# A change to a kernel

A Trainium2 kernel in raw Bass. Each change is traced through the code before it is run; then its result is given, and at the end why.

## The inputs

From the reference program:

~~~python
kernel_name = 'mk_xattn_ffn_d1_seqx_r8_fc46c3'
~~~

The reference program's inputs, by name, type and shape:

~~~text
x: float32 [32, 56, 512]
ctx_4096: float32 [32, 1500, 512]
L0_xattn_Wq: float32 [1536, 512]
L0_xattn_Wk: float32 [384, 512]
L0_xattn_Wv: float32 [384, 512]
L0_xattn_Wo: float32 [512, 1536]
L0_ffn_W_gate: float32 [512, 8]
L0_ffn_b_gate: float32 [8]
L0_ffn_W_e: float32 [8, 512, 512]
L0_ffn_b_e: float32 [8, 512]
~~~

## The kernel

This version passes the check below. Parts that the changes do not touch are left out, as marked.

~~~python
from contextlib import ExitStack
import concourse.bass as bass
from concourse import mybir
F32 = mybir.dt.float32
F32R = mybir.dt.float32r
U32 = mybir.dt.uint32
I32 = mybir.dt.int32
ALU = mybir.AluOpType
ACT = mybir.ActivationFunctionType
AX = mybir.AxisListType
P = 128
B, Q, D = 32, 56, 512
S = 1500
H, KV, HD = 16, 4, 96
G = H // KV
E = 8
EPS = 1e-5
SCALE = float(HD) ** -0.5
KT = D // P
ROWS = B * Q
SL = S + Q
GQ = G * Q
KD = KV * HD
HH = H * HD
PIECE = P - HD
KTILES = KD // P
CHUNKS = 3
CS = S // CHUNKS
HALVES_C = 2
KH = KT // HALVES_C
LOADS = CHUNKS * HALVES_C
RAW = 3
VT = 125
VTC = CS // VT
NVT = S // VT
GROUPS = 4
GR = ROWS // GROUPS
RT = 112
GT = GR // RT
MQ = HH // P
MK = MQ + KTILES
NOUT = MK + GT
WQP = HH // KD
OSLOTS, OBANKS = 3, 4
TURN_AFTER = NOUT - 4
HALVES = 2 * KV
HALF = GQ // 2
EDGE = (CHUNKS - 1) * CS
ENDS = (SL - EDGE) // 2
EARLY_PARTS = (CHUNKS - 1) * KV
# ... lines 51 to 53 left out
NU = KV * UNITS
SBANKS = 4
AHEAD = 3
PRING = 4
NPROJ = CHUNKS * KTILES + NVT
NHI = 2 * CHUNKS * KTILES + NVT
OT = ROWS // P
HT = HH // P
WOT = HT // LOADS
CAP = ROWS
# ... lines 64 to 69 stand in the diff
START = 1
TERMS = ((0, 0), (0, 1), (1, 0))
def wait_apart(eng, sem, value, waited):
    eng.wait_ge(sem, value)
    eng.sem_inc(waited, 1)
def f(ap):
    return ap.bitcast(F32)
def load_ctx(sp, stream, io, b, n, first=False):
    if not (first and n < RAW):
        sp.wait_ge(stream["lo"], b * LOADS + n - RAW + 1)
    k = n % HALVES_C * KH
    sp.dma_start(stream["raw"][:, n % RAW], io["ctx"][b, n // HALVES_C, :, k:k + KH, :]).then_inc(stream["loaded"][n % RAW], 16)
def split(pool, stream, b, n, raw, parts):
    wait_apart(pool, stream["loaded"][n % RAW], b * 32 + n // RAW * 16 + 16, stream["waited"])
    hi, lo = parts
    pool.tensor_scalar(hi, raw, 1.0, 0.0, ALU.mult, ALU.add).then_inc(stream["hi"], 1)
    pool.wait_ge(stream["hi"], b * LOADS + n + 1)
    pool.tensor_tensor(lo[:, 0:1], raw[:, 0:1], f(hi[:, 0:1]), ALU.subtract)
    pool.tensor_tensor(lo[:, 1:2], raw[:, 1:2], f(hi[:, 1:2]), ALU.subtract).then_inc(stream["lo"], 1)
def split_ctx(pool, stream, b, n):
    c, k = n // HALVES_C, n % HALVES_C * KH
    split(pool, stream, b, n, stream["raw"][:, n % RAW], [p[:, c, k:k + KH] for p in stream["parts"]])
def load_wo(sp, stream, io, n):
    sp.wait_ge(stream["lo"], B * LOADS + n - RAW + 1)
    raw = stream["raw_full"][:, n % RAW].rearrange("p (t d) -> p t d", d=D)
    sp.dma_start(raw, io["wo"][:, n * WOT:(n + 1) * WOT]).then_inc(stream["loaded"][n % RAW], 16)
def split_wo(pool, stream, n):
    split(pool, stream, B, n, stream["raw_full"][:, n % RAW].rearrange("p (t d) -> p t d", d=D),
          [p[:, n * WOT:(n + 1) * WOT] for p in stream["wo"]])
# ... lines 99 to 107 left out
def spread_inverse(sp, stream, scratch, b, home):
    sp.wait_ge(stream["inverse_stored"], b * 16 + 16)
    sp.dma_start(home[1], scratch["rz"][bass.ds(b, 1)].broadcast_to([HD, H * Q])).then_inc(stream["back_loaded"], 16)
def normalize(pool, stream, b, home):
# ... lines 112 to 114 left out
    pool.tensor_tensor(home[0][:, half:], home[0][:, half:], home[1][:, half:], ALU.mult).then_inc(stream["normalized"], 1)
# ... lines 116 to 119 left out
def load_rows(sp, scratch, t, att, loaded):
    sp.dma_start(att, scratch["att"].rearrange("(k p) r -> p k r", p=P)[:, :, bass.ds(t * P, P)]).then_inc(loaded, 16)
def project(nc, w, stream, io, scratch):
    with ExitStack() as ctx:
        sb = lambda name, shape, dt=F32: ctx.enter_context(nc.sbuf_tensor(name, shape, dt))
        sem = lambda name: ctx.enter_context(nc.semaphore(name))
        w_raw = sb("w_raw", [P, 2, KT, KD])
        wq = [sb(f"wq_{n}", [P, KT, HH], F32R) for n in ("hi", "lo")]
# ... lines 128 to 133 left out
        eps = sb("eps_p", [P, 1])
        ident = sb("ident_p", [P, P])
        xt = [sb(f"xt_{n}", [P, 2, KT, GR], F32R) for n in ("hi", "lo")]
        warm = sb("warm_p", [P, 1])
        out = [sb(f"proj_out_{n}", [P, OSLOTS, GR], F32R) for n in ("hi", "lo")]
        pt = [ctx.enter_context(nc.psum_tensor(f"ps_xt{i}", [P, GR], F32)) for i in range(KT)]
        po = [ctx.enter_context(nc.psum_tensor(f"ps_out{i}", [P, GR], F32)) for i in range(OBANKS)]
        waited = sem("waited_p")
        x_loaded = sem("x_loaded")
        first_loaded = [sem(f"first_rows_loaded{t}") for t in range(GT)]
        w_loaded = [sem(f"w_loaded{i}") for i in range(2)]
        consts = sem("consts_ready")
# ... lines 146 to 159 left out
        with nc.Block() as block:
# ... lines 161 to 290 left out
            def _(pe):
# ... lines 292 to 294 left out
                def turn(g):
                    pe.wait_ge(normed, g * GT + GT)
                    pe.wait_ge(xt_lo, START + g * KT)
                    for k in range(KT):
                        for t in range(GT):
                            mm = pe.transpose(pt[k][:, t * RT:(t + 1) * RT], xn[:, t, k * P:(k + 1) * P], ident[0:RT, 0:RT])
                        mm.then_inc(turned, 1)
                def product(g, n):
                    pe.wait_ge(out_lo, START + bank_free(g, n))
                    last = 3 * KT - 1
                    for j in range(3 * KT):
# ... lines 306 to 308 left out
                        if n < MK:
                            stat = wq[a][:, k, n * P:(n + 1) * P] if n < MQ else w["wk"][a][:, k, (n - MQ) * P:(n - MQ + 1) * P]
                            mm = pe.matmul(po[n % OBANKS][:, :], stat, xt[b][:, g % 2, k, :], start=(j == 0), stop=(j == last))
                        else:
                            t = n - MK
                            mm = pe.matmul(po[n % OBANKS][0:RT, 0:KD], xt[a][:, g % 2, k, t * RT:(t + 1) * RT], w["wv"][b][:, k, :],
                                           start=(j == 0), stop=(j == last))
                    mm.then_inc(out_done, 1)
# ... lines 317 to 336 left out
def value_parts(t):
    first = (CHUNKS - 1) * KTILES
    return (first + max(2 * t - 1, 0), first + 2 * t if 0 < t < READY - 1 else PARTS)
def attend(nc, w, stream, io, scratch):
    with ExitStack() as ctx:
        sb = lambda name, shape, dt=F32: ctx.enter_context(nc.sbuf_tensor(name, shape, dt))
        sem = lambda name: ctx.enter_context(nc.semaphore(name))
        ct = stream["parts"]
        kt = [sb("keys_hi", [HD, KV, SL], F32R), sb("keys_lo", [HD + HALVES, KV, SL], F32R)]
        vt_hi = sb("values_hi", [VT, NVT + 1, KV, HD + 1], F32R)
        vt_lo = sb("values_lo", [VT, NVT + 1, KV, HD], F32R)
        q = [sb("queries_hi", [HD + HALVES, KV * GQ], F32R), sb("queries_lo", [HD, KV * GQ], F32R)]
        pr = sb("probs", [VT, PRING, 2 * GQ])
        prs = [sb(f"probs_{n}", [VT, PRING, 2 * GQ], F32R) for n in ("hi", "lo")]
        mpart = sb("max_parts", [HALF, HALVES, CHUNKS])
        mrow = sb("max_rows", [HALF, P])
        own = sb("own_half", [HALVES, HALVES, HALF])
        ident = sb("ident_a", [HALF, HALF])
# ... lines 355 to 360 stand in the diff
        ctx_lo = stream["lo"]
        qk_loaded, v_loaded = sem("qk_loaded"), sem("v_loaded")
        cleared = sem("ident_cleared")
        consts = sem("consts_ready_a")
        proj_done = sem("proj_done")
# ... lines 366 to 370 left out
        first_loaded = sem("first_rows_loaded")
        o_copied = sem("o_copied")
        stored = stream["stored"]
        normalized, att_stored = stream["normalized"], stream["att_stored"]
        q_d = [s[0:HH].rearrange("(h d) (b q) -> b d h q", d=HD, q=Q) for s in scratch["qk"]]
        k_d = [s[HH:HH + KD].rearrange("(i r) (b q) -> b i r q", r=P, q=Q) for s in scratch["qk"]]
        with nc.Block() as block:
            @block.sync
            def _(sp):
                for s in stored:
                    sp.sem_inc(s, START)
                sp.sem_inc(att_stored, START)
                def load_qk(b):
                    for i in range(2):
                        sp.dma_start(f(q[i][0:HD, :]).rearrange("d (h q) -> d h q", q=Q), q_d[i][b]).then_inc(qk_loaded, 16)
                        rows = k_d[i][b]
                        sp.dma_start(f(kt[i][0:HD, 0:KTILES, S:SL]),
                                     rows[:, 0:HD].rearrange("i r q -> r i q")).then_inc(qk_loaded, 16)
                        for j in range(KTILES):
                            sp.dma_start(f(kt[i][j * PIECE:(j + 1) * PIECE, KTILES, S:SL]),
                                         rows[j, HD:P]).then_inc(qk_loaded, 16)
# ... lines 392 to 394 left out
                def store(b, h):
                    sp.wait_ge(o_copied, START + b * KV + h + 1)
                    c = slice(h * GQ, (h + 1) * GQ)
                    sp.dma_start(scratch["raw_att"][b, :, c], osb[0:HD, h % 2, :]).then_inc(stored[h % 2], 16)
                    sp.dma_start(scratch["z"][bass.ds(b, 1), c], osb[HD:HD + 1, h % 2, :]).then_inc(stored[h % 2], 16)
# ... lines 400 to 409 left out
                sp.wait_ge(consts, 3)
                load_v(0)
                def batch(b, first=False):
                    for n in range(RAW):
                        load_ctx(sp, stream, io, b + 1, n)
                    if not first:
                        bring_back(b - 1)
                    for n in range(RAW, LOADS):
                        load_ctx(sp, stream, io, b + 1, n)
                    for h in range(KV - 1):
                        store(b, h)
                    sp.wait_ge(scores_done, b * NU + NU)
                    load_qk(b + 1)
                    store(b, KV - 1)
                    sp.wait_ge(pv_done, START + b * NU + NU)
                    load_v(b + 1)
                batch(0, first=True)
                with sp.Fori(1, B - 1) as b:
                    batch(b)
# ... lines 429 to 443 stand in the diff
                projections_stored(pool, stream)
                for n, ap in enumerate((f(vt_hi[:, NVT]), f(vt_lo[:, NVT]), mrow[:], ident[:], own[:])):
                    pool.memset(ap, 0.0).then_inc(cleared, 1)
                    pool.wait_ge(cleared, n + 1)
                for n, (ap, value) in enumerate(((kt[1][HD:HD + HALVES], -1.0), (vt_hi[:, 0:NVT, :, HD:HD + 1], 1.0),
                                                 (vt_hi[0:Q, NVT, :, HD:HD + 1], 1.0))):
                    pool.memset(f(ap), value).then_inc(consts, 1)
                    pool.wait_ge(consts, n + 1)
                pool.affine_select(out=ident[:], in_=ident[:], compare_op=ALU.not_equal, fill=1.0, base=0,
                                   pattern=[[-1, HALF]], channel_multiplier=1).then_inc(consts, 1)
                pool.wait_ge(consts, 4)
                pool.affine_select(out=own[:], in_=own[:], compare_op=ALU.not_equal, fill=1.0, base=0,
                                   pattern=[[-1, HALVES], [0, HALF]], channel_multiplier=1).then_inc(consts, 1)
                pool.sem_inc(normalized, START)
                def split_next(b):
                    for n in range(LOADS):
                        if n % HALVES_C == 0:
                            pool.wait_ge(proj_done, (b - 1) * NPROJ + CHUNKS * KTILES + (n // HALVES_C + 1) * VTC)
                        split_ctx(pool, stream, b, n)
                split_next(1)
                with pool.Fori(2, B) as b:
                    normalize(pool, stream, b - 2, home)
# ... lines 466 to 478 stand in the diff
                    act.sem_inc(s, START)
                projections_stored(act, stream)
                def keys(b, c, i):
                    s = slice(c * CS, (c + 1) * CS)
                    n = c * KTILES + i
                    act.wait_ge(proj_done, b * NPROJ + n + 1)
                    act.copy(kt[0][0:HD, i, s], pproj[n % 2][0:HD, 0:CS]).then_inc(proj_hi, 1)
                    act.copy(kt[0][i * PIECE:(i + 1) * PIECE, KTILES, s], pproj[n % 2][HD:P, 0:CS]).then_inc(proj_hi, 1)
                def values(b, t):
                    n = CHUNKS * KTILES + t
                    act.wait_ge(proj_done, b * NPROJ + n + 1)
                    act.copy(vt_hi[:, t, :, 0:HD], pproj[n % 2][0:VT, 0:KD].rearrange("p (h d) -> p h d", d=HD)).then_inc(proj_hi, 1)
                def exp(b, u):
# ... lines 492 to 497 left out
                    if u == 2:
                        act.wait_ge(att_stored, START + b * 16)
# ... lines 500 to 595 left out
            def _(pe):
                pe.sem_inc(pv_done, START)
                def project_keys(b, c, i):
# ... lines 599 to 602 left out
                    for j in range(3 * KT):
                        a, v = TERMS[j % 3]
                        mm = pe.matmul(pproj[n % 2][:, 0:CS], w["wk"][a][:, j // 3, i * P:(i + 1) * P], ct[v][:, c, j // 3, :],
                                       start=(j == 0), stop=(j == 3 * KT - 1))
                    mm.then_inc(proj_done, 1)
                def project_values(b, t, part):
# ... lines 609 to 613 left out
                    for j in range(part * half, part * half + half):
                        a, v = TERMS[j % 3]
                        mm = pe.matmul(pproj[n % 2][0:VT, 0:KD], ct[a][:, t // VTC, j // 3, s], w["wv"][v][:, j // 3, :],
# ... lines 617 to 619 left out
                def max_scores(b, p):
# ... lines 621 to 626 left out
                    for i in range(2):
# ... lines 628 to 631 left out
                        mm = pe.matmul(psc[0:HALF, 2 * (p % 2) + i, 0:s.stop - s.start], q[0][0:HD, h * HALF:(h + 1) * HALF],
# ... lines 633 to 638 left out
                def scores(b, u):
# ... lines 640 to 645 left out
                    for n, t in enumerate(tiles):
# ... lines 647 to 654 left out
                        mm = pe.matmul(o, kt[1][:, h, s], q[0][:, c], start=False, stop=True)
                    mm.then_inc(scores_done, 1)
                def weigh(b, u):
# ... lines 658 to 661 left out
                    if h == 0 and j < UNITS - 1:
                        pe.wait_ge(proj_lo, START + b * NPROJ + CHUNKS * KTILES + 2 * j + 2)
                    if j == 0 and h >= 2:
                        pe.wait_ge(o_copied, START + b * KV + h - 1)
                    tiles = (2 * j, 2 * j + 1) if j < UNITS - 1 else (NVT,)
                    for n, t in enumerate(tiles):
                        c = slice(n * GQ, (n + 1) * GQ)
                        o = pav[0:HD + 1, h % 2, 0:GQ]
                        hi, lo = (x[:, u % PRING, c] for x in prs)
                        pe.matmul(o, vt_hi[:, t, h], hi, start=(t == 0), stop=False)
                        pe.matmul(pav[0:HD, h % 2, 0:GQ], vt_lo[:, t, h], hi, start=False, stop=False)
                        mm = pe.matmul(o, vt_hi[:, t, h], lo, start=False, stop=(t == NVT))
                    mm.then_inc(pv_done, 1)
                with pe.Fori(0, B) as b:
# ... lines 676 to 695 left out
                        weigh(b, u)
def combine(nc, stream, early, io, scratch):
    with ExitStack() as ctx:
# ... lines 699 to 725 stand in the diff
        pt = ctx.enter_context(nc.psum_tensor("ps_t", [P, KT, P], F32))
        pg = ctx.enter_context(nc.psum_tensor("ps_g", [P, E], F32))
        pr = ctx.enter_context(nc.psum_tensor("ps_rank", [P, E], F32))
        loaded = [sem(f"rows_loaded{i}") for i in range(2)]
        x_loaded = [sem(f"x_rows_loaded{i}") for i in range(2)]
        small_loaded, consts = sem("small_loaded"), sem("consts_g")
# ... lines 732 to 736 left out
        logits_ready, top_ready, index_ready = sem("logits_ready"), sem("top_ready"), sem("index_ready")
        index_f_ready, sel_ready, tot_ready = sem("index_f_ready"), sem("sel_ready"), sem("tot_ready")
        turned, xt_done, g_done = sem("turned_g"), sem("xt_ready"), sem("gate_logits")
        ranked, place_ready, each_ready, spot_ready, placed = (sem(n) for n in ("ranked", "place_ready", "each_ready", "spot_ready", "placed"))
        cum_ready, cleared, scattered = early["cum_ready"], sem("ids_cleared"), early["scattered"]
# ... lines 742 to 746 left out
        b_loaded, b_hi, b_lo, b_moved = sem("be_loaded"), sem("be_hi_ready"), sem("be_lo_ready"), early["b_moved"]
        be_raw, be, be_lo = stream["raw_full"][0:E, 2, 0:D], early["be"], stream["raw_full"][32:32 + E, 2, 0:D]
        x_v = io["x"].rearrange("(t r) d -> t r d", r=P)
        with nc.Block() as block:
            @block.sync
            def _(sp):
                def load(t):
                    load_rows(sp, scratch, t, att[t % 2], loaded[t % 2])
                def load_x(t):
                    sp.dma_start(x[:, t % 2], x_v[t]).then_inc(x_loaded[t % 2], 16)
                def load_expert(e):
                    if e >= 2:
                        sp.wait_ge(e_lo, e - 1)
                    sp.dma_start(w_raw[:, e % 2], io["we"][:, e, 0:EARLY_W]).then_inc(e_loaded[e % 2], 16)
                def store_rows(t):
                    sp.wait_ge(x1_done, t + 1)
                    sp.dma_start(scratch["x1"][t], x1[:, t % 2]).then_inc(x1_stored[t % 2], 16)
                    sp.wait_ge(normed, t + 1)
                    sp.dma_start(scratch["xn"][t * P:(t + 1) * P], xn[:]).then_inc(xn_stored, 16)
                load(1)
                load_x(0)
                for s in stream["stored"]:
# ... lines 769 to 775 stand in the diff
                spread_inverse(sp, stream, scratch, B - 1, home)
                sp.wait_ge(consts, 9)
                sp.dma_start(scratch["ids"].rearrange("(j p) c -> j (p c)", p=P), zeros[:]).then_inc(cleared, 16)
                for t in range(OT):
                    if t + 2 < OT:
                        if t > 0:
                            sp.wait_ge(a_lo, START + t)
                        if t + 2 == OT - 1:
                            sp.wait_ge(stream["att_stored"], START + B * 16)
                        load(t + 2)
                    if t > 0:
                        store_rows(t - 1)
                    if t == 0:
# ... lines 789 to 796 stand in the diff
                            load_late(sp, early, io, e)
                    if t + 2 < OT:
                        sp.wait_ge(x1_done, t + 1)
                        load_x(t + 2)
                store_rows(OT - 1)
                for s in range(2):
                    sp.wait_ge(x1_stored[s], 16 * OT // 2)
# ... lines 804 to 818 stand in the diff
                normalize(pool, stream, B - 1, home)
                def split_expert(e):
                    raw, (hi, lo) = w_raw[:, e % 2], (p[:, e] for p in early["parts"])
                    wait_apart(pool, e_loaded[e % 2], 16 * (e // 2) + 16, waited_pool)
                    pool.tensor_scalar(hi, raw, 1.0, 0.0, ALU.mult, ALU.add).then_inc(e_hi, 1)
                    pool.wait_ge(e_hi, e + 1)
                    n = EARLY_W // LO_PIECES
                    for i in range(LO_PIECES):
                        c = slice(i * n, (i + 1) * n)
                        op = pool.tensor_tensor(lo[:, c], raw[:, c], f(hi[:, c]), ALU.subtract)
                    op.then_inc(e_lo, 1)
                def scatter(t):
                    pool.wait_ge(placed, t + 1)
# ... lines 832 to 845 stand in the diff
                    act.wait_ge(loaded[t % 2], (t + t % 2) // 2 * 16)
                    act.wait_ge(o_done, START + t - 1)
                    act.copy(ats[0][t % 2], att[t % 2]).then_inc(a_hi, 1)
                def deviation(t):
                    act.wait_ge(aggregated, t + 1)
                    act.activation(std[:], mv[:, 1:2], ACT.Sqrt, bias=eps[:]).then_inc(std_done, 1)
                def turn(t):
                    act.wait_ge(turned, START + t + 1)
                    if t > 0:
                        act.wait_ge(g_done, t)
                    act.copy(xt[:], pt[:]).then_inc(xt_done, 1)
                act.sem_inc(a_hi, 1)
# ... lines 858 to 864 stand in the diff
                        split(t + 2)
                    turn(t)
                act.wait_ge(o_done, START + OT)
# ... lines 868 to 870 left out
            def _(dve):
                for s in (a_lo, logits_ready):
                    dve.sem_inc(s, START)
                def split(t):
                    dve.wait_ge(a_hi, t + 1)
                    dve.tensor_tensor(ats[1][t % 2], att[t % 2], f(ats[0][t % 2]), ALU.subtract).then_inc(a_lo, 1)
                def norm(t):
# ... lines 878 to 882 left out
                    dve.tensor_tensor(x1[:, s], po[s][:], x[:, s], ALU.add).then_inc(x1_done, 1)
                    dve.wait_ge(x1_done, t + 1)
                    dve.bn_stats(stats[:], x1[:, s]).then_inc(stats_done, 1)
# ... lines 886 to 890 left out
                    dve.wait_ge(turned, START + t)
                    if t > 0:
                        dve.wait_ge(xn_stored, 16 * t)
# ... lines 894 to 900 stand in the diff
                    dve.max_index(topi[:], top[:], lg[:]).then_inc(index_ready, 1)
                    dve.wait_ge(index_ready, t + 1)
                    dve.tensor_copy(topf[:], topi[:]).then_inc(index_f_ready, 1)
                    dve.wait_ge(index_f_ready, t + 1)
                    for n in range(2):
                        dve.tensor_scalar(sels[:, t, n, :], iota[:], topf[:, n:n + 1], None, ALU.is_equal).then_inc(sel_ready, 1)
                    dve.wait_ge(sel_ready, 2 * t + 2)
                    dve.tensor_tensor(tot[:], sels[:, t, 0, :], sels[:, t, 1, :], ALU.add).then_inc(tot_ready, 1)
                def put(t):
                    dve.wait_ge(ranked, t + 1)
                    dve.tensor_tensor(place[:], pr[:], base[:], ALU.add).then_inc(place_ready, 1)
                    dve.wait_ge(place_ready, t + 1)
                    dve.tensor_tensor(each[:], sels[:, t], place[:].unsqueeze(1).broadcast_to([P, 2, E]), ALU.mult).then_inc(each_ready, 1)
                    dve.wait_ge(each_ready, t + 1)
# ... lines 915 to 926 stand in the diff
                        split(t + 2)
                    if t > 1:
                        put(t - 2)
# ... lines 930 to 938 left out
            def _(pe):
                for s in (o_done, turned):
                    pe.sem_inc(s, START)
                def turn(t):
# ... lines 943 to 945 left out
                    for k in range(KT):
                        mm = pe.transpose(pt[:, k, :], xn[:, k * P:(k + 1) * P], ident[:])
                    mm.then_inc(turned, 1)
                def logits(t):
# ... lines 950 to 957 stand in the diff
                    pe.wait_ge(cum_ready, START + t)
                    pe.matmul(pr[:], allones[:], cum[:], start=False, stop=True).then_inc(ranked, 1)
                def output(t, parts):
# ... lines 961 to 966 stand in the diff
                            logits(t - 2)
                        if t > 0 and j == (n - 14 if last else n - 6):
                            turn(t - 1)
                        if t > 1 and j == n - 6:
                            rank(t - 2)
# ... lines 972 to 981 stand in the diff
                    output(t, [x[t % 2] for x in ats])
                rank(OT - 2)
                turn(OT - 1)
                logits(OT - 1)
                rank(OT - 1)
def load_late(sp, early, io, e):
    if e >= LATE_RING:
        sp.wait_ge(early["late_lo"], e - LATE_RING + 1)
    sp.dma_start(early["late_raw"][:, e % LATE_RING], io["we"][:, e, EARLY_W:]).then_inc(early["late_loaded"][e % LATE_RING], 16)
# ... lines 991 to 993 left out
def split_late_lo(dve, early, e):
    dve.wait_ge(early["late_hi"], e + 1)
    dve.tensor_tensor(early["late_parts"][1][:, e], early["late_raw"][:, e % LATE_RING], f(early["late_parts"][0][:, e]),
                      ALU.subtract).then_inc(early["late_lo"], 1)
def experts(nc, stream, early, io, scratch, out_d):
    with ExitStack() as ctx:
        sb = lambda name, shape, dt=F32: ctx.enter_context(nc.sbuf_tensor(name, shape, dt))
        sem = lambda name: ctx.enter_context(nc.semaphore(name))
        ident, allones, cum = (early[n] for n in ("ident", "allones", "cum"))
# ... lines 1003 to 1005 left out
        x1_all = [stream["raw_full"][:].rearrange("p n c -> p (n c)")[:, t * D:(t + 1) * D] for t in range(X1_RAW)]
# ... lines 1007 to 1018 left out
        sels, spots, base = (early[n] for n in ("selected", "spots", "bases"))
        past, before = (x1_more[0:1, 2 + i, 0:NT * E].rearrange("p (j e) -> p j e", e=E) for i in range(2))
        expert, begin, row, rows = (x1_more[0:1, 4 + i, 0:NT] for i in range(4))
        expert_i = sb("expert_i", [1, NT], I32)
        id_row, id_rows = sb("id_row", [NT, 1], U32), y[0:NT, 0, 0:P]
        index = sb("index", [P, NT], U32)
        po = [ctx.enter_context(nc.psum_tensor(f"ps_e{i}", [P, D], F32)) for i in range(XRING)]
        pt = [ctx.enter_context(nc.psum_tensor(f"ps_x{i}", [P, KT, P], F32)) for i in range(2)]
        pb = [ctx.enter_context(nc.psum_tensor(f"ps_bias{i}", [P, D], F32)) for i in range(2)]
        ptab = ctx.enter_context(nc.psum_tensor("ps_table", [P, D], F32))
        pcnt, prow, pid = ptab[:, 0:E], ptab[0:NT, 64:65], ptab[:, 128:128 + NT]
        consts = sem("consts_e")
        counted, table, row_turned, row_ready = sem("counted"), sem("table"), sem("row_turned"), sem("row_ready")
# ... lines 1032 to 1042 left out
        with nc.Block() as block:
# ... lines 1044 to 1097 left out
            def _(act):
                def hi(j):
# ... lines 1100 to 1116 left out
            def _(dve):
# ... lines 1118 to 1159 left out
                def lo(j):
# ... lines 1161 to 1165 left out
                for j in range(NT):
# ... lines 1167 to 1173 left out
                    dve.tensor_tensor(y[:, s], po[s][:], bias[:, bass.ds(e, 1), :].rearrange("p e d -> p (e d)"), ALU.add).then_inc(biased, 1)
                for t in range(OT):
# ... lines 1176 to 1178 left out
                    dve.tensor_tensor(x1_all[t], x1_all[t], xg[:, s], ALU.add).then_inc(one_added, 1)
                    dve.wait_ge(one_added, t + 1)
                    dve.tensor_tensor(x1_all[t], x1_all[t], y[:, s], ALU.add).then_inc(added, 1)
            @block.tensor
            def _(pe):
# ... lines 1184 to 1187 left out
                def turn(j):
# ... lines 1189 to 1191 left out
                    for k in range(KT):
                        mm = pe.transpose(pt[j % 2][:, k, :], xg[:, j % XRING, k * P:(k + 1) * P], ident[:])
                    mm.then_inc(turned, 1)
                def product(j, e):
# ... lines 1196 to 1198 left out
                    for i, (k, home, c, d0, d1) in enumerate(PIECES):
                        w = (we_early, we_late)[home]
                        for a, v in TERMS:
                            mm = pe.matmul(po[j % XRING][:, d0:d1], xs[a][:, j % XRING, k, :],
                                           w[v][:, bass.ds(e, 1), c:c + d1 - d0].rearrange("p e d -> p (e d)"),
                                           start=(i == 0 and (a, v) == TERMS[0]), stop=(i == len(PIECES) - 1 and (a, v) == TERMS[-1]))
                    mm.then_inc(e_done, 1)
                pe.wait_ge(early["cum_ready"], START + OT)
                pe.matmul(pcnt, allones[:], cum[:], start=True, stop=True).then_inc(counted, 1)
                pe.wait_ge(early["b_moved"], 16)
                pe.wait_ge(consts, 8)
# ... lines 1210 to 1216 stand in the diff
                pe.transpose(pid, id_rows[:], ident[0:NT, 0:NT]).then_inc(ids_turned, 1)
                pe.wait_ge(table, 12)
# ... lines 1219 to 1227 left out
def build(nc, io, out_d):
    scratch = {
        "qk": [nc.dram_tensor(f"qk_{n}", (HH + KD, ROWS), F32, kind="Internal").ap() for n in ("hi", "lo")],
        "v": [nc.dram_tensor(f"v_{n}", (ROWS, KD), F32, kind="Internal").ap() for n in ("hi", "lo")],
        "att": nc.dram_tensor("att_t", (HH, ROWS), F32, kind="Internal").ap(),
        "raw_att": nc.dram_tensor("att_raw", (B, HD, H * Q), F32, kind="Internal").ap(),
        "z": nc.dram_tensor("row_sums", (B, H * Q), F32, kind="Internal").ap(),
        "rz": nc.dram_tensor("inverse_sums", (B, H * Q), F32, kind="Internal").ap(),
        "x1": nc.dram_tensor("x1_rows", (OT, P, D), F32, kind="Internal").ap(),
        "xn": nc.dram_tensor("xn_rows", (ROWS, D), F32, kind="Internal").ap(),
        "ids": nc.dram_tensor("token_ids", ((E * SLOTS + 1) * P, 1), F32, kind="Internal").ap(),
        "y": nc.dram_tensor("expert_rows", (NT * P, D), F32, kind="Internal").ap(),
    }
    with ExitStack() as ctx:
        parts = ctx.enter_context(nc.sbuf_tensor("parts", [P, 2, HT * D], F32R))
        wo = [parts[:, i].rearrange("p (t d) -> p t d", d=D) for i in range(2)]
        raw = ctx.enter_context(nc.sbuf_tensor("raw", [P, RAW, WOT * D], F32))
        sem = lambda name: ctx.enter_context(nc.semaphore(name))
# ... lines 1246 to 1252 stand in the diff
            "loaded": [sem(f"ctx_loaded{i}") for i in range(RAW)],
            "sums": ctx.enter_context(nc.sbuf_tensor("sums", [H, Q], F32)),
            "inverse": ctx.enter_context(nc.sbuf_tensor("inverse", [H, Q], F32)),
            "attended": ctx.enter_context(nc.sbuf_tensor("attended", [HD + 1, 2, GQ], F32)),
            "stored": [sem(f"attended_stored{i}") for i in range(2)], "back_loaded": sem("back_loaded"),
            "normalized": sem("normalized"), "att_stored": sem("att_stored"),
            "first_hi": sem("first_rows_hi"), "first_lo": sem("first_rows_lo"),
            "proj_stored": [sem(f"proj_stored{i}") for i in range(OSLOTS)],
            "sums_loaded": sem("sums_loaded"), "inverted": sem("sums_inverted"), "inverse_stored": sem("inverse_stored"),
            "hi": sem("ctx_hi_ready"), "lo": sem("ctx_lo_ready"), "waited": sem("ctx_waited"),
        }
        with ExitStack() as inner:
            w = {"wk": wk, "wv": [inner.enter_context(nc.sbuf_tensor(f"wv_{n}", [P, KT, KD], F32R)) for n in ("hi", "lo")]}
            project(nc, w, stream, io, scratch)
            attend(nc, w, stream, io, scratch)
        sb = lambda name, shape, dt=F32: ctx.enter_context(nc.sbuf_tensor(name, shape, dt))
        early = {
            "parts": [sb(f"we_early_{n}", [P, E, EARLY_W], F32R) for n in ("hi", "lo")],
            "late_parts": [parts[:, i].rearrange("p (e c) -> p e c", e=E) for i in range(2)],
            "late_raw": raw[:].rearrange("p n c -> p (n c)").rearrange("p (n c) -> p n c", n=LATE_RING),
            "late_loaded": [sem(f"we_late_loaded{i}") for i in range(LATE_RING)],
            "late_hi": sem("we_late_hi"), "late_lo": sem("we_late_lo"), "e_hi": sem("we_early_hi"), "e_lo": sem("we_early_lo"),
# ... lines 1275 to 1282 stand in the diff
        combine(nc, stream, early, io, scratch)
        experts(nc, stream, early, io, scratch, out_d)
def kernel(x, ctx_4096, L0_xattn_Wq, L0_xattn_Wk, L0_xattn_Wv, L0_xattn_Wo, L0_ffn_W_gate, L0_ffn_b_gate,
# ... lines 1286 to 1295 left out
    arrays = {
        "x": np.asarray(x).reshape(ROWS, D),
        "ctx": np.asarray(ctx_4096).reshape(B, CHUNKS, CS, KT, P).transpose(0, 1, 4, 3, 2),
        "wq": stationary(np.asarray(L0_xattn_Wq)),
        "wk": stationary(wk_tiles),
        "wv": stationary(np.asarray(L0_xattn_Wv)),
        "wo": stationary(np.asarray(L0_xattn_Wo)),
        "wg": np.asarray(L0_ffn_W_gate).reshape(KT, P, E).transpose(1, 0, 2),
        "bg": np.asarray(L0_ffn_b_gate).reshape(1, E),
        "we": np.asarray(L0_ffn_W_e).reshape(E, KT, P, D).transpose(2, 0, 1, 3).reshape(P, E, KT * D),
# ... lines 1306 to 1309 left out
    io = {k: nc.dram_tensor(f"in_{k}", v.shape, F32, kind="ExternalInput").ap() for k, v in arrays.items()}
# ... lines 1311 to 1314 left out
~~~

## The check

Each version is built for the chip and then run in the instruction-level simulator with its race detector on. The run must end, and the outputs must be finite and agree with the reference within bounds. A version can fail by a data race, a semaphore race, a deadlock, NaN or inf, wrong values, a read of memory that it has not written, or a refusal by the build. The simulator fills memory that was never written with NaN and refuses most reads of bytes that still belong to an earlier tile.

## Change 1, to the kernel above

~~~diff
--- before.py
+++ after.py
@@ -64,6 +64,7 @@
 SLOTS = CAP // P
 NT = (2 * ROWS + E * (P - 1)) // P
 EARLY_W, LATE_W = 2 * D + D // 2, D // 2 + D
+EXPERT_AT = (0, 1, 3, 4, 6, 7, 9, 10)
 LATE_RING, LO_PIECES = 4, 4
 XRING, X1_RAW = 3, 6
 PIECES = ((0, 0, 0, 0, D), (1, 0, D, 0, D), (2, 0, 2 * D, 0, D // 2), (2, 1, 0, D // 2, D), (3, 1, D // 2, 0, D))
@@ -355,6 +356,7 @@
         sums, inverse = stream["sums"], stream["inverse"]
         osb = stream["attended"]
         home = [pr[0:HD, n:n + 2, :].rearrange("p n c -> p (n c)") for n in (2, 0)]
+        first = f(w["wv"][0][:]).rearrange("p k c -> p (k c)").rearrange("p (k r) -> p k r", r=P)
         pproj = [ctx.enter_context(nc.psum_tensor(f"ps_proj{i}", [P, 512], F32)) for i in range(2)]
         psc = ctx.enter_context(nc.psum_tensor("ps_scores", [P, SBANKS, 512], F32))
         pav = ctx.enter_context(nc.psum_tensor("ps_attended", [P, 2, 512], F32))
@@ -429,15 +431,14 @@
                 for n in range(RAW):
                     load_wo(sp, stream, io, n)
                 bring_back(B - 2)
+                sp.wait_ge(proj_done, B * NPROJ)
+                sp.wait_ge(att_stored, START + (B - 1) * 16)
+                load_rows(sp, scratch, 0, first, first_loaded)
                 load_wo(sp, stream, io, RAW)
                 store(B - 1, 0)
                 for n in range(RAW + 1, LOADS):
                     load_wo(sp, stream, io, n)
-                store(B - 1, 1)
-                sp.wait_ge(stream["lo"], (B + 1) * LOADS)
-                sp.wait_ge(att_stored, START + (B - 1) * 16)
-                load_rows(sp, scratch, 0, stream["first"], first_loaded)
-                for h in range(2, KV):
+                for h in range(1, KV):
                     store(B - 1, h)
             @block.gpsimd
             def _(pool):
@@ -466,13 +467,17 @@
                     split_next(b)
                 normalize(pool, stream, B - 2, home)
                 pool.wait_ge(proj_done, B * NPROJ)
-                for n in range(LOADS):
+                for n in range(LOADS - 1):
                     split_wo(pool, stream, n)
-                (hi, lo), raw = stream["first_parts"], stream["first"]
-                pool.wait_ge(first_loaded, 16)
-                pool.tensor_scalar(hi, raw, 1.0, 0.0, ALU.mult, ALU.add).then_inc(stream["first_hi"], 1)
-                pool.wait_ge(stream["first_hi"], 1)
-                pool.tensor_tensor(lo, raw, f(hi), ALU.subtract).then_inc(stream["first_lo"], 1)
+                    if n == RAW - 1:
+                        (hi, lo), third = stream["first_parts"], HT // 3
+                        pool.wait_ge(first_loaded, 16)
+                        pool.tensor_scalar(hi, first, 1.0, 0.0, ALU.mult, ALU.add).then_inc(stream["first_hi"], 1)
+                        pool.wait_ge(stream["first_hi"], 1)
+                        for i in range(3):
+                            k = slice(i * third, (i + 1) * third)
+                            op = pool.tensor_tensor(lo[:, k], first[:, k], f(hi[:, k]), ALU.subtract)
+                        op.then_inc(stream["first_lo"], 1)
             @block.scalar
             def _(act):
                 for s in (exp_done, o_copied):
@@ -699,27 +704,28 @@
         sb = lambda name, shape, dt=F32: ctx.enter_context(nc.sbuf_tensor(name, shape, dt))
         sem = lambda name: ctx.enter_context(nc.semaphore(name))
         wg = sb("w_gate", [P, KT, E])
-        bg = sb("b_gate", [1, E])
+        bg = sb("b_gate", [P, E])
         ident, allones = early["ident"], early["allones"]
-        upper = sb("upper", [P, P])
+        upper = sb("upper", [P, P], F32R)
         zeros = sb("zeros", [SLOTS * E + 1, P])
         counts = [sb(f"iota_{n}", [P, c], I32) for n, c in (("experts", E), ("bases", E), ("tokens", OT))]
         iota, base = sb("iota_f", [P, E]), early["bases"]
         ids, pos, cum = early["ids"], early["pos"], early["cum"]
         eps = sb("eps_g", [P, 1])
         wo = stream["wo"]
-        att = [stream["first"], sb("att", [P, HT, P])[:]]
+        att = [stream["rows"], sb("att", [P, HT, P])[:]]
         ats = [[home, sb(f"att_{n}", [P, HT, P], F32R)[:]] for home, n in zip(stream["first_parts"], ("hi", "lo"))]
         home = [sb(f"last_{n}", [HD, H * Q])[:] for n in ("attended", "inverse")]
         x = sb("x_rows", [P, 2, D])
         x1 = sb("x1", [P, 2, D])
+        upper_f = x1[:, 1, 0:P]
         stats, mv, std, rstd = sb("stats_g", [P, 6]), sb("mv_g", [P, 2]), sb("std_g", [P, 1]), sb("rstd_g", [P, 1])
         xn = sb("xn_g", [P, D])
         xt = sb("xt_g", [P, KT, P])
         lg = sb("logits", [P, E])
         top, topi = sb("top", [P, E]), sb("top_index", [P, E], U32)
         topf = sb("top_index_f", [P, E])
-        sels, tot = early["selected"], sb("selected_sum", [P, E])
+        sels, tot = early["selected"], sb("selected_sum", [P, E], F32R)
         place, each, spots = sb("place", [P, E]), sb("place_of_each", [P, 2, E]), early["spots"]
         w_raw = sb("we_raw", [P, 2, EARLY_W])
         po = [ctx.enter_context(nc.psum_tensor(f"ps_o{i}", [P, D], F32)) for i in range(2)]
@@ -769,7 +775,7 @@
                     sp.wait_ge(s, START + B * 64)
                 load_back(sp, stream, scratch, B - 1, home)
                 sp.dma_start(wg[:], io["wg"]).then_inc(small_loaded, 16)
-                sp.dma_start(bg[:], io["bg"]).then_inc(small_loaded, 16)
+                sp.dma_start(bg[:], io["bg"].broadcast_to([P, E])).then_inc(small_loaded, 16)
                 sp.dma_start(be_raw, io["be"]).then_inc(b_loaded, 16)
                 load_x(1)
                 store_inverse(sp, stream, scratch, B - 1)
@@ -789,8 +795,8 @@
                         store_att(sp, stream, scratch, B - 1, home)
                         sp.wait_ge(b_lo, 1)
                         sp.dma_start(f(be[E:2 * E, :]), be_lo).then_inc(b_moved, 16)
-                    if t < E:
-                        load_expert(t)
+                    if t in EXPERT_AT:
+                        load_expert(EXPERT_AT.index(t))
                     if t == OT - 1:
                         sp.wait_ge(a_lo, START + OT - 2)
                         for e in range(LATE_RING):
@@ -804,15 +810,18 @@
                 sp.wait_ge(xn_stored, 16 * OT)
             @block.gpsimd
             def _(pool):
-                for ap, value in ((eps, EPS), (ident, 0.0), (allones, 1.0), (upper, 0.0), (zeros, 0.0), (cum, 0.0)):
-                    pool.memset(ap[:], value).then_inc(consts, 1)
+                for ap, value in ((eps, EPS), (ident, 0.0), (allones, 1.0), (upper_f, 0.0), (zeros, 0.0), (cum, 0.0)):
+                    pool.memset(ap[:].bitcast(F32), value).then_inc(consts, 1)
                 for ap, step, each_row in zip(counts, (1, CAP, P), (0, 0, 1)):
                     pool.iota(ap[:], pattern=[[step, ap.shape[1]]], base=0, channel_multiplier=each_row).then_inc(consts, 1)
+                split_wo(pool, stream, LOADS - 1)
                 pool.wait_ge(consts, 9)
                 pool.affine_select(out=ident[:], in_=ident[:], compare_op=ALU.not_equal, fill=1.0, base=0,
                                    pattern=[[-1, P]], channel_multiplier=1).then_inc(consts, 1)
-                pool.affine_select(out=upper[:], in_=upper[:], compare_op=ALU.is_ge, fill=1.0, base=0,
+                pool.affine_select(out=upper_f, in_=upper_f, compare_op=ALU.is_ge, fill=1.0, base=0,
                                    pattern=[[-1, P]], channel_multiplier=1).then_inc(consts, 1)
+                pool.wait_ge(consts, 11)
+                pool.tensor_copy(upper[:], upper_f).then_inc(consts, 1)
                 for dst, src in zip((iota, base, ids), counts):
                     pool.tensor_copy(dst[:], src[:]).then_inc(consts, 1)
                 pool.sem_inc(cum_ready, START)
@@ -832,14 +841,12 @@
                     for n in range(2):
                         pool.indirect_dma_start(out=scratch["ids"], out_offset=bass.IndirectOffsetOnAxis(pos[:, t, n:n + 1], 0),
                                                 in_=ids[:, t:t + 1], in_offset=None).then_inc(scattered, 16)
-                for e in range(2):
-                    split_expert(e)
                 pool.wait_ge(cleared, 16)
-                pool.wait_ge(consts, 14)
+                pool.wait_ge(consts, 15)
                 for t in range(OT):
                     scatter(t)
-                    if t + 2 < E:
-                        split_expert(t + 2)
+                    if t in EXPERT_AT:
+                        split_expert(EXPERT_AT.index(t))
             @block.scalar
             def _(act):
                 def split(t):
@@ -858,7 +865,7 @@
                 split(1)
                 act.wait_ge(b_loaded, 16)
                 act.copy(be[0:E, :], be_raw).then_inc(b_hi, 1)
-                act.wait_ge(consts, 14)
+                act.wait_ge(consts, 15)
                 for t in range(OT):
                     deviation(t)
                     if t + 2 < OT:
@@ -894,7 +901,7 @@
                     dve.tensor_scalar(xn[:], x1[:, s], mv[:, 0:1], rstd[:], ALU.subtract, ALU.mult).then_inc(normed, 1)
                 def gate(t):
                     dve.wait_ge(g_done, t + 1)
-                    dve.tensor_copy(lg[:], pg[:]).then_inc(logits_ready, 1)
+                    dve.tensor_tensor(lg[:], pg[:], bg[:], ALU.add).then_inc(logits_ready, 1)
                     wait_apart(dve, logits_ready, START + t + 1, waited)
                     dve.max(top[:], lg[:]).then_inc(top_ready, 1)
                     wait_apart(dve, top_ready, t + 1, waited)
@@ -915,12 +922,13 @@
                     dve.tensor_reduce(spots[:, t, :].unsqueeze(2), each[:], AX.X, ALU.add).then_inc(spot_ready, 1)
                     dve.wait_ge(spot_ready, t + 1)
                     dve.tensor_copy(pos[:, t, :], spots[:, t, :]).then_inc(placed, 1)
-                    dve.tensor_tensor(cum[:], cum[:], tot[:], ALU.add).then_inc(cum_ready, 1)
+                    dve.tensor_tensor(cum[:], f(cum[:]), f(tot[:]), ALU.add).then_inc(cum_ready, 1)
                 invert_sums(dve, stream, B - 1)
                 split(1)
                 dve.wait_ge(b_hi, 1)
                 dve.tensor_tensor(be_lo.bitcast(F32R), be_raw, f(be[0:E, :]), ALU.subtract).then_inc(b_lo, 1)
-                dve.wait_ge(consts, 14)
+                dve.wait_ge(consts, 15)
+                dve.wait_ge(small_loaded, 32)
                 for t in range(OT - 1):
                     norm(t)
                     if t + 2 < OT:
@@ -950,8 +958,8 @@
                     pe.wait_ge(xt_done, t + 1)
                     pe.wait_ge(logits_ready, START + t)
                     for k in range(KT):
-                        pe.matmul(pg[:], xt[:, k, :], wg[:, k, :], start=(k == 0), stop=False)
-                    pe.matmul(pg[:], allones[0:1, :], bg[:], start=False, stop=True).then_inc(g_done, 1)
+                        mm = pe.matmul(pg[:], xt[:, k, :], wg[:, k, :], start=(k == 0), stop=(k == KT - 1))
+                    mm.then_inc(g_done, 1)
                 def rank(t):
                     pe.wait_ge(tot_ready, t + 1)
                     pe.matmul(pr[:], upper[:], tot[:], start=True, stop=False)
@@ -961,6 +969,8 @@
                     n = 3 * HT
                     last = t == OT - 1
                     for j in range(n):
+                        if t == 0 and j % (3 * WOT) == 0:
+                            pe.wait_ge(stream["lo"], B * LOADS + j // (3 * WOT) + 1)
                         mm = pe.matmul(po[t % 2][:], parts[TERMS[j % 3][0]][:, j // 3, :], wo[TERMS[j % 3][1]][:, j // 3, :],
                                        start=(j == 0), stop=(j == n - 1))
                         if t > 1 and j == n // 4:
@@ -972,10 +982,9 @@
                             if last:
                                 logits(t - 1)
                     mm.then_inc(o_done, 1)
-                pe.wait_ge(stream["lo"], (B + 1) * LOADS)
                 pe.wait_ge(stream["first_lo"], 1)
                 output(0, stream["first_parts"])
-                pe.wait_ge(consts, 14)
+                pe.wait_ge(consts, 15)
                 pe.wait_ge(small_loaded, 32)
                 for t in range(1, OT):
                     pe.wait_ge(a_lo, START + t)
@@ -1210,7 +1219,7 @@
                 for n in range(E - 2):
                     spread_bias(n)
                 pe.wait_ge(table, 11)
-                pe.matmul(prow, rows[:], allones[0:1, 0:1], start=True, stop=True).then_inc(row_turned, 1)
+                pe.matmul(prow, rows[:], f(allones[0:1, 0:1]), start=True, stop=True).then_inc(row_turned, 1)
                 for n in range(E - 2, E):
                     spread_bias(n)
                 pe.wait_ge(ids_loaded, 16)
@@ -1246,7 +1255,7 @@
         wk = [ctx.enter_context(nc.sbuf_tensor(f"wk_{n}", [P, KT, KD], F32R)) for n in ("hi", "lo")]
         wk_flat = [x[:].rearrange("p k c -> p (k c)") for x in wk]
         stream = {
-            "raw_full": raw, "first": raw[:].rearrange("p n c -> p (n c)")[:, 0:HH].rearrange("p (k r) -> p k r", r=P),
+            "raw_full": raw, "rows": raw[:].rearrange("p n c -> p (n c)")[:, 0:HH].rearrange("p (k r) -> p k r", r=P),
             "first_parts": [x.rearrange("p (k r) -> p k r", r=P) for x in wk_flat],
             "raw": raw[:, :, 0:KH * CS].rearrange("p n (k s) -> p n k s", s=CS), "wo": wo,
             "parts": [parts[:, i, 0:CHUNKS * KT * CS].rearrange("p (c k s) -> p c k s", c=CHUNKS, k=KT) for i in range(2)],
@@ -1275,8 +1284,8 @@
             "xs": [x.rearrange("p (s k r) -> p s k r", s=XRING, k=KT) for x in wk_flat],
             "pick": wk_flat[0][0:2 * E, 0:E * P].rearrange("p (e r) -> p e r", r=P),
             "be": sb("be", [2 * E, D], F32R), "b_moved": sem("be_moved"),
-            "ident": sb("ident_g", [P, P]), "allones": sb("all_ones", [P, P]),
-            "ids": sb("token_ids_f", [P, OT]), "pos": sb("places", [P, OT, 2], U32), "cum": sb("cumulated", [P, E]),
+            "ident": sb("ident_g", [P, P]), "allones": sb("all_ones", [P, P], F32R),
+            "ids": sb("token_ids_f", [P, OT]), "pos": sb("places", [P, OT, 2], U32), "cum": sb("cumulated", [P, E], F32R),
             "selected": sb("selected", [P, OT, 2, E]), "spots": sb("spots", [P, OT, 2]), "bases": sb("bases", [P, E]),
             "cum_ready": sem("cum_ready"), "scattered": sem("ids_scattered"),
         }
~~~

### Trace

1. Hunks in order.
- `EXPERT_AT` is added.
- `first` becomes a view of `wv[0]`.
- SP's tail in attend moves `load_rows(0)` up and drops `sp.wait_ge(stream["lo"], (B + 1) * LOADS)`.
- Pool's tail splits wo 0..4, with the first rows split after n = 2.
- In combine, `bg` is widened, `upper`/`tot`/`allones`/`cum` become F32R, `att[0]` becomes `stream["rows"]`, and `upper_f` sits in `x1` slot 1.
- `bg` is loaded by broadcast, and expert loads and splits follow `EXPERT_AT`.
- Pool gains `split_wo(LOADS - 1)`, and `consts` now ends at 15.
- The gate bias moves to DVE.
- PE waits on `lo` group by group.
- `f(allones)` is used in experts.

2. Shape of `first`. `wv[0]` is [128, 4, 384], or 1536 floats, viewed as [128, 12, 128]. HT = 1536/128 = 12, so it fits exactly. The last readers of `wv[0]` are `project_values`. SP waits `proj_done, B * NPROJ` before the DMA, and `proj_done` is incremented by each last matmul. That wait closes it.

3. Could SP's new wait deadlock? The old `load_wo(RAW)` waited `lo >= B*LOADS + 1`, which needs Pool's `split_wo(0)`, which itself follows `pool.wait_ge(proj_done, B * NPROJ)`. The same dependency therefore stood at this point already. `att_stored >= START + 31*16` needs batch 30 stored. That follows from `bring_back(B - 2)`, whose body is not printed, and from Pool's `normalize(B - 2)`, which precedes the splits. No printed line makes a cycle.

4. Ring of wo loads: LOADS = 6, RAW = 3.
- Loads 0, 1, 2 go to slots 0, 1, 2.
- Load 3 (slot 0) waits lo = 32*6 + 1, load 4 (slot 1) waits +2, load 5 (slot 2) waits +3.
- Pool splits 0, 1, 2, then waits `first_loaded`, whose DMA was issued before load 3. It then splits 3 and 4.
- Split 5 is left for combine.
The first rows' hi/lo go to `wk_flat`, whose readers ended with `proj_done`. The three pieces of 4 tiles cover 12, and the last one increments.

5. Removed wait. The old SP line `wait_ge(stream["lo"], (B + 1) * LOADS)` meant that all six raw loads had been split before SP went on to combine. What in combine uses `raw` now?
- `att[0] = stream["rows"]` covers floats 0..1535, so slot 0 and half of slot 1 (each slot is WOT*D = 1024 floats). `load(2)` follows `sp.wait_ge(consts, 9)`. Those increments come from Pool after splits 3 and 4. Ordered.
- `be_raw = stream["raw_full"][0:E, 2, 0:D]` is slot 2, partitions 0..7, floats 0..511.
- `be_lo` is slot 2, partitions 32..39.

6. Slot 2 holds wo load 5, since 5 % 3 = 2. In combine Pool runs six memsets, three iotas, then `split_wo(pool, stream, LOADS - 1)`, which reads `raw_full[:, 2]` over all 128 partitions and 1024 floats: once for hi, then twice for lo. What orders SP's `sp.dma_start(be_raw, io["be"]).then_inc(b_loaded, 16)` after those reads? SP's sequence before it is `load(1)`, `load_x(0)`, the waits `stored >= START + B * 64`, `load_back`, and the `wg` and `bg` DMAs. `stored` counts the output stores of attend, fed through `o_copied`, and says nothing about Pool's split 5. `load_back`'s body is not printed. The visible waits include neither `lo >= 198` nor `loaded[2]`. SP's `consts, 9` wait comes later, and even it precedes split 5 on Pool.

7. Would a barrier at the end of attend's Block help? The split is inside combine's own block, so a barrier between blocks orders nothing here. Further, load 5's DMA itself, for which Pool waits through `loaded[2]`, writes the same bytes as the `be` DMA. The Trainium skill's DMA page says that two DMAs through one engine or queue are not ordered and that only the completion semaphore orders them. There is a write against read on partitions 0..7. The DVE write of `be_lo` waits `b_hi`, which comes from `b_loaded`, not from split 5, so it too can meet Pool's reads on partitions 32..39. This is the finding.

8. Remaining places. `consts`: 6 + 3 = 9, two selects 11, the upper copy 12, three copies 15. The waits of 15 match. `upper_f` in `x1` slot 1 is read before 15, and DVE first writes `x1` after `consts, 15`. Closed.

9. Experts: load e = 2 at SP t = 3 needs `e_lo >= 1`, from Pool after scatter(0), from `put(0)` in DVE trip 2. That trip needs row loads and `xn` stores issued by SP at t ≤ 2. Last, e = 7 at t = 10 needs split 5 at t = 7, after `put(7)` in DVE trip 9. No cycle.

10. Gate: `pg[:]` is the only PSUM input of the DVE add, and `bg` is [128, 8] in SBUF, guarded by `small_loaded, 32`. The matmul group ends with stop at k = 3. Rank: both matmuls now have F32R on both sides, `cum` and `tot` are small integers, and `f(...)` pairs with the F32 `rows` in experts. The F32 memset into F32R storage matches the form used for `vt_hi` in the version that passed.

11. PE waits in output(0): j = 0, 6, ..., 30 wait lo = 193..198. Split 5 arrives in combine and depends on no PE work of combine. No hang.

12. Weighing: no certain build refusal or hang appears. The unordered `be` DMA into raw slot 2, while wo piece 5 is being split, exists on every schedule as a missing order. It is expected to be reported as a data race before any wrong value is compared.

Verdict before the run: it fails with a data race (chance of passing: 5 in 100).

### Result

The version failed with a data race.

~~~text
RaceCondition: Single-core race (core 0)
WRITE(raw) without proper synchronization with prior op READ(raw) which is Pool instruction #685, but this WRITE is only synchronized with Pool instructions through #675. The current op is SDMA packets on HWDGE queue of SP (qSPDynamicHW) engines 0,1,2,3,4,5,6,7 (#1165 on engine 0).
Prior Instruction I-4544 :  PL TensorScalarPtr out=[dt.float32r@parts_set+5120:[[12288, 128], [1, 1024]]] in=[dt.float32@raw_set+2048:[[3072, 128], [1, 1024]], 1, 0] op0=AluOpType.mult reverse0=False op1=AluOpType.add reverse1=False apply_transpose=False is_tensor_scalar_addr=False is_scalar_tensor_tensor=False is_tensor_tensor_scan=False negate_second_output=False  update:S[ctx_hi_ready]++1
Current Instruction I-4393 :  SP DMACopy out=[dt.float32@raw_set+2048:[[3072, 8], [1, 512]]] in=[dt.float32@in_be_set:[[512, 8], [1, 512]]] queue=qSPDynamicHW mode=Copy oob_is_err=True cce_op=AluOpType.bypass single_packet=False ant_dge_precooked=True  update:S[be_loaded]+=16
~~~

## Trying a fix

Step 6 found it: Pool #685 (I-4544, `raw_set+2048`, output `parts_set+5120`) is split 5's hi read, and I-4393 is the `be_raw` DMA, synchronized only through #675. Waiting for `lo` at 198 before that DMA also covers load 5 and, through `b_hi`, `be_lo`.

~~~diff
--- before.py
+++ after.py
@@ -777,4 +777,5 @@
                 sp.dma_start(wg[:], io["wg"]).then_inc(small_loaded, 16)
                 sp.dma_start(bg[:], io["bg"].broadcast_to([P, E])).then_inc(small_loaded, 16)
+                sp.wait_ge(stream["lo"], (B + 1) * LOADS)
                 sp.dma_start(be_raw, io["be"]).then_inc(b_loaded, 16)
                 load_x(1)
~~~

Count 198 is reached by the last subtraction of split 5, which itself follows `loaded[2]`, so no access to slot 2 is left open. Pool reaches that split after memsets and iotas alone, before `normalize`, and load 5 is already issued, so the wait should close no cycle. The risk left is a later fault in combine that the race hid: the expert order, the F32R ranks or an unprinted line. Passing is likely. Chance of passing: 86 in 100.

The patched version passed the check.

The pass confirms that the wait for 198 closes the race on slot 2 and adds no deadlock in the simulator; the patched version was not run on a chip. The patch cures the fault and keeps every hunk, though none was tested alone. `load_x(1)`, which writes only `x`, now also stands behind the wait, though it needs no order after split 5.

## Why change 1 failed

The deciding rule is the one in the message: a write must be synchronized with the prior read of its bytes. The Trainium skill's page "Trainium Architecture — The Big Picture" says that the engines run in parallel and synchronize only through semaphores; here SP issues the write and Pool makes the read. Before the change all six splits of `wo` ran in attend, and SP waited there for the last of them before it reached combine. A chip could overwrite eight partitions before or during the split and spoil `wo`; no chip run is shown here.

The trace in hindsight. The forecast was right, and steps 5 to 7 decided it. Step 6 is false in "all 128 partitions and 1024 floats: once for hi, then twice for lo": the two subtractions take `raw[:, 0:1]` and `raw[:, 1:2]`, 512 floats each, so the slot is read once for lo. Step 5's list leaves out `load_late`, which writes `raw` through `late_raw`; SP waits for `a_lo` first, and that chain passes through `o_done` and PE's wait for 198 in `output(0)`, so those writes are ordered. Step 3 leaned on the unprinted `bring_back`, step 6 on the unprinted `load_back`, and step 2 on the unprinted increment in `project_values`. The pass of the patched version settles, for the simulator, the doubts on deadlock, F32R operands and `consts`. The second pairs named in step 7, load 5 against the `be` DMA and `be_lo` against Pool's reads, are ordered there, since both later writes follow the wait.

To carry over. When a read of a staging slot moves into a later phase, or the wait that covered it is removed, list every later write to that slot and check that a chain of waits, direct or through other engines, still orders it after the slot's earlier reads and writes.
